# A change to a kernel

A Trainium2 kernel in Tile. Each change is traced through the code before it is run; then its result is given, and at the end why.

## The inputs

From the reference program:

~~~python
kernel_name = 'mk_conv_seq_d2_conv_nhwc256_1bb9ec'
~~~

The reference program's inputs, by name, type and shape:

~~~text
x: float32 [4, 64, 64, 256]
L0_conv_Wq: float32 [256, 32]
L0_conv_bq: float32 [32]
L0_conv_Wk: float32 [256, 32]
L0_conv_bk: float32 [32]
L0_conv_Wv: float32 [256, 256]
L0_conv_bv: float32 [256]
L0_conv_gamma: float32 []
L1_conv_w_perc: float32 [768, 1, 3, 3]
L1_conv_b_perc: float32 [768]
L1_conv_w_up1: float32 [512, 768, 1, 1]
L1_conv_b_up1: float32 [512]
L1_conv_w_up2: float32 [256, 512, 1, 1]
L1_conv_b_up2: float32 [256]
L1_conv_w_qkv: float32 [768, 256]
L1_conv_b_qkv: float32 [768]
~~~

## The kernel

This version passes the check below. Parts that the changes do not touch are left out, as marked.

~~~python
from contextlib import ExitStack
from itertools import chain
import concourse.bass as bass
import concourse.tile as tile
from concourse import mybir
from concourse.masks import make_identity
from concourse._compat import with_exitstack
F32 = mybir.dt.float32
AF = mybir.ActivationFunctionType
ALU = mybir.AluOpType
AX = mybir.AxisListType
PSUM = bass.MemoryType.PSUM
P = 128
B, H, W, C = 4, 64, 64, 256
N = H * W
CQK = C // 8
CH = C // P
HP, WP = H + 2, W + 2
NB = 512
RB = NB // W
NBLK = N // NB
NT = N // P
TPB = NB // P
TAPS = 9
KR, KW = 4, W // 2
HALO = KR // 2
QR, QW = KR + 2, KW + 1
UP = KR // 2 + 1
MULT = 3
NPC = MULT * CH
HID = 2 * C
NHC = HID // P
NEG = -1.0e30
GRP = P // CQK
NG = NT // GRP
NSLOT = B * NBLK
WATCH_MAX = 1.0e22
LAG_PERC, LAG_HID, LAG_ATT = 2, 3, 5
# ... lines 39 to 58 left out
):
    nc = tc.nc
    const = ctx.enter_context(tc.tile_pool(name="const", bufs=1))
    def loaded(src, name, shape=None, queue=None):
        t = const.tile(list(shape or src.shape), F32, tag=name, name=name)
        (queue or nc.sync).dma_start(out=t, in_=src)
        return t
    ones = const.tile([P, P], F32, tag="ones", name="ones")
    watched = const.tile([P, NB], F32, tag="watched", name="watched")
    bad = const.tile([P, 1], mybir.dt.int32, tag="bad", name="bad")
    def unshifted():
        fctx = ExitStack()
        pool = fctx.enter_context(tc.tile_pool(name="fast", bufs=1))
        psum = fctx.enter_context(tc.tile_pool(name="fastp", bufs=1, space=PSUM))
        def tile_of(shape, tag, name, bufs=1):
            return pool.tile(shape, F32, tag=tag, name=name, bufs=bufs)
        def bank(tag, name):
            return psum.tile([P, NB], F32, tag=tag, name=name, bufs=2)
        turns = ["m"]
        def job_bank(name):
            turns.append(turns.pop(0))
            return bank("m", name) if turns[-1] == "m" else turns[-1]
        xp = pool.tile([P, CH, HP * WP], F32, tag="xp", name="xp")
        xv = xp.rearrange("p c (h w) -> p c h w", w=WP)
        def renew(slot, cs=slice(0, CH)):
            b, g = divmod(slot, NBLK)
            at = slice((1 + g * RB) * WP, (1 + (g + 1) * RB) * WP)
            nc.sync.dma_start(out=xp[:, cs, at], in_=x[b, :, cs, at])
        wqk = pool.tile([P, CH, 2, CQK], F32, tag="wqk", name="wqk")
        nc.scalar.dma_start(out=wqk, in_=w_qk)
# ... lines 89 to 94 left out
        bqk2 = pool.tile([P, 1], F32, tag="bqk2", name="bqk2")
# ... lines 96 to 100 left out
        renew(3)
        nc.gpsimd.memset(ones, 1.0)
        nc.gpsimd.memset(watched, 0.0)
        for c in range(CH):
            nc.gpsimd.memset(xp[:, c, 0:WP], 0.0)
            nc.gpsimd.memset(xp[:, c, (HP - 1) * WP :], 0.0)
        near = pool.tile([P, 2, QR, QW], F32, tag="near", name="near")
# ... lines 108 to 120 left out
        ident = pool.tile([P, P], F32, tag="ident", name="ident")
        make_identity(nc, ident)
        def watch(values):
            nc.gpsimd.tensor_tensor(watched, watched, values, ALU.add)
        queries, keys, values, staged = {}, {}, {}, {}
# ... lines 126 to 152 left out
        def project_qk(s):
# ... lines 154 to 161 left out
            st = tile_of([P, NB], "st", f"st_{s}")
# ... lines 163 to 169 left out
            for r in range(2):
# ... lines 171 to 178 left out
                if s + r:
                    nc.sync.dma_start(
                        out=packed[:, bass.ts(s + r, NB)], in_=st[at : at + CQK, :]
                    )
        def project_v(s, pair, tag="m"):
            xc = staged[s]
            if pair == 0:
                values[s] = tile_of([P, TPB, C], "v", f"v_{s}", NBLK + 1)
            ps = bank(tag, f"v_{s}_{pair}")
            for i in range(2):
                for kin in range(CH):
                    nc.tensor.matmul(
                        ps[:, i * C : (i + 1) * C],
                        lhsT=xc[:, kin, bass.ts(2 * pair + i, P)], rhs=wv[:, kin, :],
                        start=(kin == 0), stop=(kin == CH - 1),
                    )
            nc.vector.tensor_tensor(
                values[s][:, 2 * pair : 2 * pair + 2, :],
                ps.rearrange("p (t c) -> p t c", c=C),
                bv.unsqueeze(1).to_broadcast([P, 2, C]),
                ALU.add,
            )
        def projections(s):
            pair = [lambda: project_qk(s)] if s % 2 == 0 else []
            return pair + [lambda: project_v(s, 0), lambda: project_v(s, 1)]
        def spread_queries(s):
            queries[s] = tile_of([P, NB], "qa", f"qa_{s}", 2)
            for j in range(GRP):
                nc.sync.dma_start(
                    out=queries[s][j * CQK : (j + 1) * CQK, :],
                    in_=packed[:, bass.ts(s, NB)],
                )
        energies, weights, sums, accs = {}, {}, {}, {}
        def energy(s, G):
            e = psum.tile([P, GRP, NB], F32, tag="e", name=f"e_{s}_{G}", bufs=1)
            key = keys[s - s % NBLK + G]
            for j in range(GRP):
                rows = slice(j * CQK, (j + 1) * CQK)
                nc.tensor.matmul(
                    e[:, j, :], lhsT=key[rows, :], rhs=queries[s][rows, :],
                    start=True, stop=True,
                )
            energies[s, G] = e
        def weight(s, G, half):
            p = tile_of([P, 2, NB], "p", f"p_{s}_{G}_{half}", 3)
            nc.scalar.activation(p, energies[s, G][:, 2 * half : 2 * half + 2, :], AF.Exp)
            weights[s, G, half] = p
        def product(s, G, half):
            p = weights[s, G, half]
            first = G == 0 and half == 0
            if first:
                accs[s] = [bank("acc", f"acc_{s}_{c}") for c in range(CH)]
            v = values[s - s % NBLK + G]
            for i in range(2):
# ... lines 233 to 238 left out
        def add_up(s, G, half):
            p = weights[s, G, half]
            if G == 0 and half == 0:
                sums[s] = tile_of([P, 2, NB], "den", f"den_{s}")
                nc.vector.tensor_copy(sums[s], p)
                return
            den = sums[s]
            nc.vector.tensor_tensor(den, den, p, ALU.add)
            if G == NG - 1 and half == 1:
                nc.vector.tensor_tensor(den[:, 0, :], den[:, 0, :], den[:, 1, :], ALU.add)
        def finish(s, parts=((0, RB),)):
            g = s % NBLK
            den, acc = sums.pop(s), accs.pop(s)
            dps = bank("m", f"dps_{s}")
            nc.tensor.matmul(dps, lhsT=ones, rhs=den[:, 0, :], start=True, stop=True)
            rden = tile_of([P, NB], "rden", f"rden_{s}", 2)
            os = [tile_of([P, NB], "o", f"o_{s}_{c}", 3) for c in range(CH)]
            for r0, r1 in parts:
                n = slice(r0 * W, r1 * W)
                nc.vector.reciprocal(rden[:, n], dps[:, n])
                for c, o in enumerate(os):
                    nc.vector.scalar_tensor_tensor(
                        o[:, n], acc[c][:, n], gam[:, 0:1], rden[:, n], ALU.mult, ALU.mult
                    )
                for c, o in enumerate(os):
                    dst = xv[:, c, 1 + g * RB + r0 : 1 + g * RB + r1, 1 : 1 + W]
                    nc.vector.tensor_tensor(
                        dst, o[:, n].rearrange("p (h w) -> p h w", w=W), dst, ALU.add
                    )
                if r1 == RB:
                    watch(den[:, 0, :])
                    watch(rden)
                    for o in os:
                        watch(o)
                yield
        percs, hids, hs = {}, {}, {}
        NPERC = NPC + 3
        def spare(name):
            return tile_of([P, TPB, C], "v", name, NBLK + 1).rearrange(
                "p (a t) c -> p a (t c)", a=2
            )
        def perceive(s, parts):
            g = s % NBLK
            ahead = s >= NSLOT - LAG_PERC
            percs.setdefault(s, {})
            def begin(i):
                if not ahead:
                    perc = tile_of([P, NB], "perc", f"perc_{s}_{i}", NPERC)
                else:
                    if i % 2 == 0:
                        percs[s, i] = spare(f"perc_{s}_{i}")
                    perc = percs[s, i - i % 2][:, i % 2, :]
                percs[s][i] = perc
                tap_of(i, 0, 0, RB)
            def tap_of(i, tap, r0, r1):
                half, j = divmod(i, MULT)
                dy, dx = divmod(tap, 3)
                acc = percs[s][i].rearrange("p (h w) -> p h w", w=W)[:, r0:r1, :]
                win = xv[:, half, g * RB + dy + r0 : g * RB + dy + r1, dx : dx + W]
                wt = wperc[:, half, j, tap : tap + 1]
                if tap == 0:
                    nc.scalar.activation(
                        acc, win, AF.Identity, bias=bperc[:, half, j : j + 1], scale=wt
                    )
                else:
                    nc.vector.scalar_tensor_tensor(acc, win, wt, acc, ALU.mult, ALU.add)
            for i, taps, r0, r1 in parts:
                if taps[0] == 0:
                    if i not in percs[s]:
                        begin(i)
                    if ahead and i + 1 < NPC:
                        begin(i + 1)
                for tap in taps:
                    if tap > 0:
                        tap_of(i, tap, r0, r1)
                        yield
        whole = [(i, range(TAPS), 0, RB) for i in range(NPC)]
        LOW = TAPS - 3
# ... lines 317 to 320 left out
        lower = [(i, range(LOW, TAPS), RB - 1, RB) for i in range(NPC)]
        def hidden(s, d):
            if d == 0:
                hids[s] = tile_of([P, NHC, NB], "hid", f"hid_{s}")
            ps = job_bank(f"hid_{s}_{d}")
            for i in range(NPC):
                nc.tensor.matmul(
                    ps, lhsT=wup1[:, i, bass.ts(d, P)], rhs=percs[s][i],
                    start=(i == 0), stop=(i == NPC - 1),
                )
            nc.scalar.activation(hids[s][:, d, :], ps, AF.Gelu, bias=bup1[:, d : d + 1])
        def below(s):
            hs[s] = tile_of([P, CH, 2, HALO + RB, KW], "h", f"h_{s}", 3)
            if s == 0:
                nc.vector.memset(hs[s][:, :, :, :HALO, :], 0.0)
            else:
                nc.scalar.copy(hs[s][:, :, :, :HALO, :], hs[s - 1][:, :, :, RB:, :])
            if s == NSLOT:
                nc.vector.memset(hs[s][:, :, :, HALO : 2 * HALO, :], 0.0)
        def pixels(s, c):
            return hs[s][:, c, :, HALO:, :].rearrange("p a h w -> p h a w")
        def update(s, c):
            g = s % NBLK
            if c == 0:
                below(s)
            ps = job_bank(f"dx_{s}_{c}")
            for d in range(NHC):
                nc.tensor.matmul(
# ... lines 349 to 351 left out
            for half in range(2):
                cols = slice(half * KW, (half + 1) * KW)
                nc.vector.scalar_tensor_tensor(
# ... lines 355 to 357 left out
                    xv[:, c, 1 + g * RB : 1 + (g + 1) * RB, 1 + cols.start : 1 + cols.stop],
                    ALU.add, ALU.add,
                )
        guides, lvs, near_ws, lsums, lrdens, pads, spares, results = [], {}, {}, {}, {}, {}, {}, {}
        wg = pool.tile([P, CH, C], F32, tag="wg", name="wg")
        small = pool.tile([P, 2 * CH + 1], F32, tag="small", name="small")
        bg, wc, bc = small[:, :CH], small[:, CH : 2 * CH], small[0:1, 2 * CH :]
        def combine_steps():
            names, ws, turned = ("wq", "wk"), [], []
            for i, name in enumerate(names):
                w = tile_of([P, CH, C], "perc", f"{name}_in", NPERC)
                nc.sync.dma_start(out=w, in_=w_qkv[:, :, i * C : (i + 1) * C])
                ws.append(w)
            yield
            for name, w in zip(names, ws):
                t = tile_of([P, CH, C], "perc", f"{name}_turned", NPERC)
                ps = job_bank(f"{name}_turning")
                for d in range(CH):
                    for kin in range(CH):
# ... lines 377 to 380 left out
                nc.vector.tensor_copy(t, ps.rearrange("p (d c) -> p d c", c=C))
                turned.append(t)
                yield
            wq, wk = turned
            ps = job_bank("wg")
# ... lines 386 to 410 left out
            nc.vector.tensor_copy(small[:, : 2 * CH], ps[:, : 2 * CH])
            nc.vector.tensor_scalar(bc, ps[0:1, 4:5], -(C**-0.5), None, ALU.mult)
            yield
        def guide(s, i):
            if s == 0 and i == 0:
                guides.append(tile_of([P, CH, UP + RB, W], "lq", "lq"))
                nc.vector.memset(guides[0][:, :, :UP, :], 0.0)
            elif i == 0:
                nc.scalar.copy(guides[0][:, :, :UP, :], guides[0][:, :, RB:, :])
            ps = job_bank(f"g_{s}_{i}")
            for kin in range(CH):
                nc.tensor.matmul(
# ... lines 423 to 425 left out
            nc.scalar.activation(
                guides[0][:, i, UP:, :].rearrange("p h w -> p (h w)"), ps, AF.Identity,
                bias=bg[:, i : i + 1],
            )
        def border(s):
            g = s % NBLK
            ps = job_bank(f"c_{s}")
            row = {0: 0, NBLK - 1: RB - 1}.get(g)
            n_side = 2 * RB
            parts = [
                (slice(half * RB, (half + 1) * RB), lambda h, half=half: h[:, :, half, half * (KW - 1)])
                for half in range(2)
            ]
            if row is not None:
                parts.append((slice(n_side, n_side + W), lambda h: h[:, row]))
            for to, of in parts:
                for kin in range(CH):
                    nc.tensor.matmul(
                        ps[0:1, to], lhsT=wc[:, kin : kin + 1], rhs=of(pixels(s, kin)),
                        start=(kin == 0), stop=(kin == CH - 1),
                    )
            n = parts[-1][0].stop
            if s < NSLOT - 1:
                pad = tile_of([1, 2 * RB + W], "pad", f"pad_{s}")
            else:
                pads["last"] = tile_of([P, NB], "st", f"pad_{s}")
                nc.gpsimd.memset(pads["last"], 0.0)
                pad = pads["last"][0:1, : 2 * RB + W]
            nc.scalar.activation(pad[:, :n], ps[0:1, :n], AF.Exp, bias=bc, scale=-(C**-0.5))
            nc.gpsimd.tensor_scalar(pad[:, :n], pad[:, :n], 3.0, None, ALU.mult)
            pads[s] = pad
            if s == NSLOT - 1:
                ends = both(pad)[1][:, 0 : W : W - 1]
                nc.gpsimd.tensor_scalar(ends, ends, 2.0 / 3.0, None, ALU.mult)
        def keys_of(s, t, half, kin):
            return hs[s][:, kin, half, t * KR : (t + 1) * KR, :].rearrange("p h w -> p (h w)")
        def local_values(s, t):
            ps = job_bank(f"lv_{s}_{t}")
            for half in range(2):
                for kin in range(CH):
# ... lines 466 to 468 left out
                        start=(kin == 0), stop=(kin == CH - 1),
                    )
            for half in range(2):
                if s < NSLOT:
                    lvs[s, t, half] = tile_of([P, C], "lv", f"lv_{s}_{t}_{half}", 8)
                else:
                    if not half:
                        pair = spare(f"lv_{s}")
                    lvs[s, t, half] = pair[:, half, :C]
                lv = lvs[s, t, half]
                nc.vector.tensor_tensor(lv, ps[:, half * C : (half + 1) * C], blv, ALU.add)
                if s >= NSLOT - 1:
                    square = tile_of([P, 2, NB], "den", f"lv_{s}_{t}_{half}_2")[:, 0, :C]
                    nc.gpsimd.tensor_tensor(square, lv, lv, ALU.mult)
                    nc.gpsimd.tensor_tensor(watched[:, :C], watched[:, :C], square, ALU.add)
        def pieces(s):
            return (
                ((s, 0), slice(0, 3), slice(3, 6)),
                ((s, 1), slice(1, 7), slice(0, 6)),
                ((s + 1, 0), slice(5, 8), slice(0, 3)),
            )
        def columns(half):
            return slice(half * (KW - 1), half * (KW - 1) + QW)
        def scores(s, half):
            g = s % NBLK
            ps = job_bank(f"s_{s}_{half}")
            tiles, rows, top = (2, QR, 0) if s < NSLOT else (1, UP, RB)
            n = tiles * rows * QW
            for t in range(tiles):
                for kin in range(CH):
                    nc.tensor.matmul(
                        ps[:, t * QR * QW : t * QR * QW + rows * QW].rearrange(
                            "p (h w) -> p h w", w=QW
                        ),
                        lhsT=keys_of(s, t, half, kin),
                        rhs=guides[0][:, kin, top + t * KR : top + t * KR + rows, columns(half)],
                        start=(kin == 0), stop=(kin == CH - 1),
                    )
            if s < NSLOT - 1:
                p = tile_of([P, 2 * QR * QW], f"lp{half}", f"lp_{s}_{half}", 2)
            else:
                if not half:
                    spares[s] = spare(f"lp_{s}")
                p = spares[s][:, half, : 2 * QR * QW]
            near_ws[s, half] = p.rearrange("p (t h w) -> p t h w", t=2, w=QW)
            nc.scalar.activation(p[:, :n], ps[:, :n], AF.Exp, scale=C**-0.5)
            engine = nc.vector if s >= NSLOT - 2 else nc.gpsimd
            pv = p[:, :n].rearrange("p (t n) -> p t n", t=tiles)
            mask = near[:, half, :rows, :].rearrange("p h w -> p (h w)")
            engine.tensor_tensor(
                pv, pv, mask.unsqueeze(1).to_broadcast([P, tiles, rows * QW]), ALU.mult
            )
            if g == 0:
                nc.gpsimd.memset(p[P // 2 :, : UP * QW], 0.0)
                if s < NSLOT:
                    nc.gpsimd.memset(p[: P // 2, UP * QW : QR * QW], 0.0)
            if s >= NSLOT - 1:
                nc.gpsimd.tensor_tensor(watched[:, :n], watched[:, :n], p[:, :n], ALU.add)
        def both(pad):
            side, line = pad[:, : 2 * RB], pad[:, 2 * RB : 2 * RB + W]
            return side.rearrange("p (w h) -> p h w", w=2), line
        def local_sum(s):
            g = s % NBLK
            t = tile_of([P, NB], "lsum", f"lsum_{s}")
            tv = t.rearrange("p (h w) -> p h w", w=W)
            engine = nc.vector if s >= NSLOT - 2 else nc.gpsimd
            engine.memset(t, 0.0)
            for half in range(2):
                for (block, t_), rows, of in pieces(s):
                    to = tv[:, rows, columns(half)]
                    engine.tensor_tensor(to, to, near_ws[block, half][:, t_, of, :], ALU.add)
            one = t[0:1, :].rearrange("p (h w) -> p h w", w=W)
            side, line = both(pads.pop(s))
            edge = one[:, :, 0 : W : W - 1]
            nc.gpsimd.tensor_tensor(edge, edge, side, ALU.add)
            for at, row in ((0, 0), (NBLK - 1, RB - 1)):
                if g == at:
                    ends = line[:, 0 : W : W - 1]
                    nc.gpsimd.tensor_scalar(ends, ends, 2.0 / 3.0, None, ALU.mult)
                    nc.gpsimd.tensor_tensor(one[:, row, :], one[:, row, :], line, ALU.add)
            watch(t)
            lsums[s] = t
        def local_denominator(s):
            ps = job_bank(f"ld_{s}")
            if s < NSLOT - 1:
                nc.tensor.matmul(ps, lhsT=ones, rhs=lsums.pop(s), start=True, stop=True)
            else:
                pv = ps.rearrange("p (h w) -> p h w", w=W)
                side, line = both(pads["last"])
                todo = [
                    (pv[:, rows, columns(half)], near_ws[block, half][:, t, of, :])
                    for half in range(2) for (block, t), rows, of in pieces(s)
                ]
                todo += [(pv[:, :, 0 : W : W - 1], side), (pv[:, RB - 1, :], line)]
                for i, (to, p) in enumerate(todo):
                    nc.tensor.matmul(
                        to, lhsT=ones, rhs=p, start=(i == 0), stop=(i == len(todo) - 1),
                        skip_group_check=True,
                    )
            lrdens[s] = tile_of([P, NB], "rden", f"lrden_{s}", 2)
            nc.vector.reciprocal(lrdens[s], ps)
            watch(lrdens[s])
        def local_product(s, c):
            b, g = divmod(s, NBLK)
            ps = job_bank(f"lo_{s}_{c}")
            pv = ps.rearrange("p (h w) -> p h w", w=W)
            todo = [(half, *piece) for half in range(2) for piece in pieces(s)]
            for i, (half, (block, t), rows, of) in enumerate(todo):
                nc.tensor.matmul(
                    pv[:, rows, columns(half)],
                    lhsT=lvs[block, t, half][:, bass.ts(c, P)],
                    rhs=near_ws[block, half][:, t, of, :],
                    start=(i == 0), stop=(i == len(todo) - 1), skip_group_check=True,
                )
            o = tile_of([P, NB], "o", f"lo_{s}_{c}", 3)
            nc.vector.tensor_tensor(o, ps, lrdens[s], ALU.mult)
            if s < NSLOT - 1:
                watch(o)
            engine, res = nc.gpsimd, o
            if s >= NSLOT - 2:
                if c == 0:
                    results[s] = tile_of([P, CH, NB], "xc", f"res_{s}", 2)
                engine, res = nc.vector, results[s][:, c, :]
            ov, rv = (t.rearrange("p (h a w) -> p h a w", a=2, w=KW) for t in (o, res))
            engine.tensor_tensor(rv, ov, pixels(s, c), ALU.add)
            nc.sync.dma_start(out=out[b, :, c, bass.ts(g, NB)], in_=res)
        def job(f, s, *args, n=NSLOT):
            return [lambda: f(s, *args)] if 0 <= s < n else []
        fetch(0)
        fetch(1)
        project_v(0, 0, "acc")
        project_qk(0)
        project_v(0, 1, "acc")
        for i in range(4, NBLK):
            renew(i)
# ... lines 604 to 614 left out
        wlv = pool.tile([P, CH, C], F32, tag="wlv", name="wlv")
        combine = combine_steps()
        def early(s):
            fetch(s)
            fetch(s + 1)
            project_qk(s)
# ... lines 621 to 623 left out
        for slot in range(NSLOT):
# ... lines 625 to 664 left out
            for point in range(points):
# ... lines 666 to 684 left out
                while stepped < min(n_steps, -(-(point + 1) * n_steps // (points - 2))):
                    next(conv, None)
                    stepped += 1
                if slot == 0 and point == NG:
                    next(combine)
                    blqk = loaded(b_lqk, "blqk")
                    wperc = loaded(w_perc, "wperc")
# ... lines 692 to 703 left out
            for _ in conv:
                pass
            if slot < NSLOT - 1:
                next(finish(slot))
        spread = psum.tile([P, GRP, NB], F32, tag="e", name="spread", bufs=1)
        turns[:] = [spread[:, 0], spread[:, 1], "m", spread[:, 2], spread[:, 3], "m"]
        last = NSLOT - 1
        conv = perceive(last, whole)
        def run(*jobs):
            for f, s, *args, steps in jobs:
                f(s, *args)
                for _ in range(steps):
                    next(conv, None)
        finishing = finish(last, ((0, 1), (1, RB)))
        next(finishing)
        run((guide, last - 2, 0, 0), (guide, last - 2, 1, 0))
        for _ in perceive(last - 1, lower):
            pass
        next(finishing)
        run(
            (scores, last - 2, 0, 1), (scores, last - 2, 1, 1), (local_sum, last - 3, 0),
            (hidden, last - 1, 0, 6), (hidden, last - 1, 1, 6), (local_denominator, last - 3, 0),
            (hidden, last - 1, 2, 6), (local_product, last - 3, 0, 1), (hidden, last - 1, 3, 6),
            (local_product, last - 3, 1, 1), (border, last - 2, 0), (update, last - 1, 0, 4),
            (update, last - 1, 1, 4), (local_values, last - 1, 0, 2), (guide, last - 1, 0, 2),
            (local_values, last - 1, 1, 2), (guide, last - 1, 1, 2), (scores, last - 1, 0, 2),
            (scores, last - 1, 1, 2), (local_sum, last - 2, 0),
        )
        for _ in conv:
            pass
        run(
            (hidden, last, 0, 0), (hidden, last, 1, 0), (local_denominator, last - 2, 0),
            (hidden, last, 2, 0), (local_product, last - 2, 0, 0), (hidden, last, 3, 0),
            (local_product, last - 2, 1, 0), (border, last - 1, 0), (update, last, 0, 0),
            (update, last, 1, 0), (below, NSLOT, 0), (local_values, last, 0, 0),
            (guide, last, 0, 0), (local_values, last, 1, 0), (guide, last, 1, 0),
            (local_values, NSLOT, 0, 0), (border, last, 0),
            (scores, last, 0, 0), (scores, last, 1, 0), (local_sum, last - 1, 0),
            (scores, NSLOT, 0, 0), (scores, NSLOT, 1, 0), (local_denominator, last - 1, 0),
            (local_product, last - 1, 0, 0), (local_product, last - 1, 1, 0),
            (local_denominator, last, 0), (local_product, last, 0, 0), (local_product, last, 1, 0),
        )
        good = tile_of([P, 3], "good", "good")
        nc.vector.tensor_reduce(good[:, 0:1], watched, axis=AX.X, op=ALU.add)
        nc.vector.tensor_scalar(good[:, 1:2], good[:, 0:1], -WATCH_MAX, None, ALU.is_ge)
        nc.vector.scalar_tensor_tensor(
            good[:, 2:3], good[:, 0:1], WATCH_MAX, good[:, 1:2], ALU.is_le, ALU.mult
        )
        ps = bank("m", "good_sum")
        nc.tensor.matmul(ps[:, :1], lhsT=ones, rhs=good[:, 2:3], start=True, stop=True)
        nc.vector.tensor_scalar(bad, ps[:, :1], P - 0.5, None, ALU.is_lt)
        fctx.close()
        return wv, bv, gam, wperc, bperc, wup1, bup1, wup2, bup2, blqk, blv
    def shifted():
        sctx = ExitStack()
        own = sctx.enter_context(tc.tile_pool(name="own", bufs=1))
        xpool = sctx.enter_context(tc.tile_pool(name="x", bufs=2))
        ps_acc = sctx.enter_context(tc.tile_pool(name="ps_acc", bufs=4, space=PSUM))
        ps_e = sctx.enter_context(tc.tile_pool(name="ps_e", bufs=2, space=PSUM))
        ps_m = sctx.enter_context(tc.tile_pool(name="ps_m", bufs=2, space=PSUM))
        def bank(pool, tag, name):
            return pool.tile([P, NB], F32, tag=tag, name=name)
        def load_x(b):
            t = xpool.tile([P, CH, HP * WP], F32, tag="xp", name=f"xps_{b}")
            nc.sync.dma_start(out=t, in_=x[b])
            return t
        wqk = own.tile([P, CH, 2, CQK], F32, tag="wqk", name="wqk")
        nc.scalar.dma_start(out=wqk, in_=w_qk)
        wqkv = own.tile([P, CH, 3 * C], F32, tag="wqkv", name="wqkv")
        nc.scalar.dma_start(out=wqkv, in_=w_qkv)
        bqk = own.tile([CQK, 2], F32, tag="bqk", name="bqk")
        nc.scalar.dma_start(out=bqk, in_=b_qk)
        ident = own.tile([P, P], F32, tag="ident", name="ident")
        make_identity(nc, ident)
        zrow = own.tile([P, WP], F32, tag="zrow", name="zrow")
        nc.gpsimd.memset(zrow, 0.0)
        mask = own.tile([P, 4, WP], F32, tag="mask", name="mask")
        nc.gpsimd.memset(mask, 0.0)
        for half in range(2):
# ... lines 783 to 792 left out
        def layer0_shifted(b, xp, pool, ppool):
            xv = xp.rearrange("p c (h w) -> p c h w", w=WP)
            def tokens(kin, row, rows):
                return xv[:, kin, 1 + row : 1 + row + rows, 1 : 1 + W]
            qa = pool.tile([CQK + 1, N], F32, tag="qa", name=f"qas_{b}")
            ka = pool.tile([CQK + 1, N], F32, tag="ka", name=f"kas_{b}")
            v = pool.tile([P, NT, C], F32, tag="v", name=f"vs_{b}")
            nc.gpsimd.memset(ka[CQK : CQK + 1, :], 1.0)
            for g in range(NBLK):
                cols = bass.ts(g, NB)
                xc = ppool.tile([P, CH, NB], F32, tag="xc", name=f"xcs_{b}_{g}", bufs=2)
# ... lines 804 to 834 left out
            def max_step(g, step):
                i, chunk = divmod(step, NBLK)
                if step == 0:
                    maxes[g] = ppool.tile(
# ... lines 839 to 848 left out
            def max_end(g):
                nmx = ppool.tile([P, TPB], F32, tag="nmx", name=f"nmxs_{b}_{g}", bufs=2)
                nc.vector.reduce_max(nmx, maxes.pop(g), axis=AX.X, negate=True)
                ps = bank(ps_m, "m", f"mrows_{b}_{g}")
                for i in range(TPB):
                    nc.tensor.transpose(ps[:1, bass.ts(i, P)], nmx[:, i : i + 1], ident)
                nc.scalar.copy(qa[CQK : CQK + 1, bass.ts(g, NB)], ps[:1, :])
# ... lines 856 to 858 left out
            for g in range(NBLK):
                acc = [bank(ps_acc, "acc", f"accs_{b}_{g}_{c}") for c in range(CH)]
                den = ppool.tile([P, NB], F32, tag="den", name=f"dens_{b}_{g}", bufs=2)
                for m in range(NT):
# ... lines 863 to 867 left out
                    p = ppool.tile([P, NB], F32, tag="p", name=f"ps_{b}_{g}_{m}", bufs=4)
# ... lines 869 to 884 left out
                rden = ppool.tile([P, NB], F32, tag="rden", name=f"rdens_{b}_{g}", bufs=1)
                nc.vector.reciprocal(rden, dps)
                for c in range(CH):
                    o = ppool.tile([P, NB], F32, tag="o", name=f"os_{b}_{g}_{c}", bufs=2)
# ... lines 889 to 895 left out
        def layer1_shifted(b, xp, pool):
            xv = xp.rearrange("p c (h w) -> p c h w", w=WP)
            hs, qs, ks, vbs, vas = {}, {}, {}, {}, {}
            def pointwise(k):
                perc = pool.tile([P, NPC, NB], F32, tag="perc", name=f"percs_{b}_{k}", bufs=2)
# ... lines 901 to 915 left out
                hid = pool.tile([P, NHC, NB], F32, tag="hid", name=f"hids_{b}_{k}", bufs=2)
# ... lines 917 to 924 left out
                h = pool.tile([P, CH, NB], F32, tag="h", name=f"hs_{b}_{k}", bufs=3)
# ... lines 926 to 940 left out
            def project(k):
                h = hs[k]
                q = pool.tile([P, CH, NB], F32, tag="q", name=f"qs_{b}_{k}", bufs=2)
                kk = pool.tile([P, CH, RB, WP], F32, tag="k", name=f"ks_{b}_{k}", bufs=3)
# ... lines 945 to 959 left out
                vb = pool.tile([P, TPB, C], F32, tag="vb", name=f"vbs_{b}_{k}", bufs=3)
# ... lines 961 to 977 left out
            def outer_values(k):
                va = pool.tile([P, TPB, C], F32, tag="va", name=f"vas_{b}_{k}", bufs=1)
# ... lines 980 to 991 left out
            def local_attention(k):
                va, vb, q = outer_values(k), vbs[k], qs[k]
                oT = [bank(ps_acc, "acc", f"oTs_{b}_{k}_{c}") for c in range(CH)]
                for t in range(TPB):
# ... lines 996 to 1012 left out
                    sm = pool.tile([P, 4 * WP], F32, tag="sm", name=f"sms_{b}_{k}_{t}", bufs=2)
# ... lines 1014 to 1017 left out
                    nmx = pool.tile([P, 1], F32, tag="nm1", name=f"nm1s_{b}_{k}_{t}", bufs=2)
                    nc.vector.reduce_max(nmx, sm, axis=AX.X, negate=True)
                    pe = pool.tile([P, 4, WP], F32, tag="pe", name=f"pes_{b}_{k}_{t}", bufs=2)
                    den = pool.tile([P, 1], F32, tag="den1", name=f"den1s_{b}_{k}_{t}", bufs=2)
# ... lines 1022 to 1024 left out
                    rden = pool.tile([P, 1], F32, tag="rd1", name=f"rd1s_{b}_{k}_{t}", bufs=2)
                    nc.vector.reciprocal(rden, den)
                    pn = pool.tile([P, 4, W], F32, tag="pn", name=f"pns_{b}_{k}_{t}", bufs=2)
# ... lines 1028 to 1035 left out
                    pTs = pool.tile([P, 2, P], F32, tag="pTs", name=f"pTss_{b}_{k}_{t}", bufs=2)
# ... lines 1037 to 1044 left out
                o = pool.tile([P, CH, NB], F32, tag="o1", name=f"o1s_{b}_{k}", bufs=2)
# ... lines 1046 to 1055 left out
        for b in range(B):
# ... lines 1057 to 1059 left out
            with tc.tile_pool(name=f"l0_{b}", bufs=1) as pool, tc.tile_pool(
# ... lines 1061 to 1063 left out
            with tc.tile_pool(name=f"l1_{b}", bufs=2) as pool:
# ... lines 1065 to 1070 left out
def kernel(**inputs):
# ... lines 1072 to 1075 left out
    def on_partitions(w):
        return w.reshape(-1, P, *w.shape[1:]).swapaxes(0, 1)
# ... lines 1078 to 1099 left out
    for name, v in laid.items():
        v = np.ascontiguousarray(v)
        arrays[f"in_{name}"] = v
        args.append(
            nc.dram_tensor(f"in_{name}", v.shape, mybir.dt.from_np(v.dtype), kind="ExternalInput").ap()
        )
    args.append(nc.dram_tensor("out_0", (B, P, CH, N), F32, kind="ExternalOutput").ap())
# ... lines 1107 to 1112 left out
~~~

## The check

Each version is built for the chip and then run in the instruction-level simulator with its race detector on. The run must end, and the outputs must be finite and agree with the reference within bounds. A version can fail by a data race, a semaphore race, a deadlock, NaN or inf, wrong values, a read of memory that it has not written, or a refusal by the build. The simulator fills memory that was never written with NaN and refuses most reads of bytes that still belong to an earlier tile. Tile gives a tile its slot at its first write; tiles of one tag take their slots in the order in which the code first writes them, while other ready work may be reordered; a deadlock over slots is found when the kernel is built.

## Change 1, to the kernel above

~~~diff
--- before.py
+++ after.py
@@ -70,6 +70,8 @@
         fctx = ExitStack()
         pool = fctx.enter_context(tc.tile_pool(name="fast", bufs=1))
         psum = fctx.enter_context(tc.tile_pool(name="fastp", bufs=1, space=PSUM))
+        ectx = ExitStack()
+        epsum = ectx.enter_context(tc.tile_pool(name="faste", bufs=1, space=PSUM))
         def tile_of(shape, tag, name, bufs=1):
             return pool.tile(shape, F32, tag=tag, name=name, bufs=bufs)
         def bank(tag, name):
@@ -77,7 +79,7 @@
         turns = ["m"]
         def job_bank(name):
             turns.append(turns.pop(0))
-            return bank("m", name) if turns[-1] == "m" else turns[-1]
+            return bank("m", name) if turns[-1] == "m" else turns[-1](name)
         xp = pool.tile([P, CH, HP * WP], F32, tag="xp", name="xp")
         xv = xp.rearrange("p c (h w) -> p c h w", w=WP)
         def renew(slot, cs=slice(0, CH)):
@@ -210,7 +212,7 @@
                 )
         energies, weights, sums, accs = {}, {}, {}, {}
         def energy(s, G):
-            e = psum.tile([P, GRP, NB], F32, tag="e", name=f"e_{s}_{G}", bufs=1)
+            e = epsum.tile([P, GRP, NB], F32, tag="e", name=f"e_{s}_{G}", bufs=1)
             key = keys[s - s % NBLK + G]
             for j in range(GRP):
                 rows = slice(j * CQK, (j + 1) * CQK)
@@ -265,12 +267,15 @@
                     nc.vector.tensor_tensor(
                         dst, o[:, n].rearrange("p (h w) -> p h w", w=W), dst, ALU.add
                     )
-                if r1 == RB:
-                    watch(den[:, 0, :])
-                    watch(rden)
-                    for o in os:
-                        watch(o)
+                if r1 < RB:
+                    yield
+            watch(den[:, 0, :])
+            if len(parts) > 1:
                 yield
+            watch(rden)
+            for o in os:
+                watch(o)
+            yield
         percs, hids, hs = {}, {}, {}
         NPERC = NPC + 3
         def spare(name):
@@ -358,7 +363,7 @@
                     xv[:, c, 1 + g * RB : 1 + (g + 1) * RB, 1 + cols.start : 1 + cols.stop],
                     ALU.add, ALU.add,
                 )
-        guides, lvs, near_ws, lsums, lrdens, pads, spares, results = [], {}, {}, {}, {}, {}, {}, {}
+        guides, lvs, near_ws, lsums, lrdens, spares, results, totals = [], {}, {}, {}, {}, {}, {}, {}
         wg = pool.tile([P, CH, C], F32, tag="wg", name="wg")
         small = pool.tile([P, 2 * CH + 1], F32, tag="small", name="small")
         bg, wc, bc = small[:, :CH], small[:, CH : 2 * CH], small[0:1, 2 * CH :]
@@ -427,10 +432,16 @@
                 guides[0][:, i, UP:, :].rearrange("p h w -> p (h w)"), ps, AF.Identity,
                 bias=bg[:, i : i + 1],
             )
+        pad = pool.tile([P, 2 * RB + W], F32, tag="pad", name="pad")
+        nc.vector.memset(pad, 0.0)
+        pad_side = pad[:, : 2 * RB].rearrange("p (w h) -> p h w", w=2)
+        pad_line = pad[:, 2 * RB :]
+        DIRECT = NSLOT - LAG_HID - 1
+        def edge_row(s):
+            return {0: 0, NBLK - 1: RB - 1}.get(s % NBLK)
         def border(s):
-            g = s % NBLK
             ps = job_bank(f"c_{s}")
-            row = {0: 0, NBLK - 1: RB - 1}.get(g)
+            row = edge_row(s)
             n_side = 2 * RB
             parts = [
                 (slice(half * RB, (half + 1) * RB), lambda h, half=half: h[:, :, half, half * (KW - 1)])
@@ -445,17 +456,11 @@
                         start=(kin == 0), stop=(kin == CH - 1),
                     )
             n = parts[-1][0].stop
-            if s < NSLOT - 1:
-                pad = tile_of([1, 2 * RB + W], "pad", f"pad_{s}")
-            else:
-                pads["last"] = tile_of([P, NB], "st", f"pad_{s}")
-                nc.gpsimd.memset(pads["last"], 0.0)
-                pad = pads["last"][0:1, : 2 * RB + W]
-            nc.scalar.activation(pad[:, :n], ps[0:1, :n], AF.Exp, bias=bc, scale=-(C**-0.5))
-            nc.gpsimd.tensor_scalar(pad[:, :n], pad[:, :n], 3.0, None, ALU.mult)
-            pads[s] = pad
-            if s == NSLOT - 1:
-                ends = both(pad)[1][:, 0 : W : W - 1]
+            one = pad[0:1, :]
+            nc.scalar.activation(one[:, :n], ps[0:1, :n], AF.Exp, bias=bc, scale=-(C**-0.5))
+            nc.gpsimd.tensor_scalar(one[:, :n], one[:, :n], 3.0, None, ALU.mult)
+            if row is not None:
+                ends = one[:, n_side : n : W - 1]
                 nc.gpsimd.tensor_scalar(ends, ends, 2.0 / 3.0, None, ALU.mult)
         def keys_of(s, t, half, kin):
             return hs[s][:, kin, half, t * KR : (t + 1) * KR, :].rearrange("p h w -> p (h w)")
@@ -522,52 +527,50 @@
                 nc.gpsimd.memset(p[P // 2 :, : UP * QW], 0.0)
                 if s < NSLOT:
                     nc.gpsimd.memset(p[: P // 2, UP * QW : QR * QW], 0.0)
-            if s >= NSLOT - 1:
+            if s >= DIRECT:
                 nc.gpsimd.tensor_tensor(watched[:, :n], watched[:, :n], p[:, :n], ALU.add)
-        def both(pad):
-            side, line = pad[:, : 2 * RB], pad[:, 2 * RB : 2 * RB + W]
-            return side.rearrange("p (w h) -> p h w", w=2), line
         def local_sum(s):
-            g = s % NBLK
             t = tile_of([P, NB], "lsum", f"lsum_{s}")
             tv = t.rearrange("p (h w) -> p h w", w=W)
-            engine = nc.vector if s >= NSLOT - 2 else nc.gpsimd
-            engine.memset(t, 0.0)
+            nc.gpsimd.memset(t, 0.0)
             for half in range(2):
                 for (block, t_), rows, of in pieces(s):
                     to = tv[:, rows, columns(half)]
-                    engine.tensor_tensor(to, to, near_ws[block, half][:, t_, of, :], ALU.add)
+                    nc.gpsimd.tensor_tensor(to, to, near_ws[block, half][:, t_, of, :], ALU.add)
             one = t[0:1, :].rearrange("p (h w) -> p h w", w=W)
-            side, line = both(pads.pop(s))
             edge = one[:, :, 0 : W : W - 1]
-            nc.gpsimd.tensor_tensor(edge, edge, side, ALU.add)
-            for at, row in ((0, 0), (NBLK - 1, RB - 1)):
-                if g == at:
-                    ends = line[:, 0 : W : W - 1]
-                    nc.gpsimd.tensor_scalar(ends, ends, 2.0 / 3.0, None, ALU.mult)
-                    nc.gpsimd.tensor_tensor(one[:, row, :], one[:, row, :], line, ALU.add)
+            nc.gpsimd.tensor_tensor(edge, edge, pad_side[0:1], ALU.add)
+            row = edge_row(s)
+            if row is not None:
+                nc.gpsimd.tensor_tensor(one[:, row, :], one[:, row, :], pad_line[0:1], ALU.add)
             watch(t)
             lsums[s] = t
+        def local_total(s):
+            ps = bank("acc", f"ld_{s}") if s >= DIRECT else job_bank(f"ld_{s}")
+            totals[s] = ps
+            if s < DIRECT:
+                nc.tensor.matmul(ps, lhsT=ones, rhs=lsums.pop(s), start=True, stop=True)
+                return
+            pv = ps.rearrange("p (h w) -> p h w", w=W)
+            todo = [
+                (pv[:, rows, columns(half)], near_ws[block, half][:, t, of, :])
+                for half in range(2) for (block, t), rows, of in pieces(s)
+            ]
+            todo.append((pv[:, :, 0 : W : W - 1], pad_side))
+            if edge_row(s) is not None:
+                todo.append((pv[:, edge_row(s), :], pad_line))
+            for i, (to, p) in enumerate(todo):
+                nc.tensor.matmul(
+                    to, lhsT=ones, rhs=p, start=(i == 0), stop=(i == len(todo) - 1),
+                    skip_group_check=True,
+                )
+        def local_reciprocal(s):
+            lrdens[s] = tile_of([P, NB], "rden", f"lrden_{s}", 2)
+            nc.vector.reciprocal(lrdens[s], totals.pop(s))
+            watch(lrdens[s])
         def local_denominator(s):
-            ps = job_bank(f"ld_{s}")
-            if s < NSLOT - 1:
-                nc.tensor.matmul(ps, lhsT=ones, rhs=lsums.pop(s), start=True, stop=True)
-            else:
-                pv = ps.rearrange("p (h w) -> p h w", w=W)
-                side, line = both(pads["last"])
-                todo = [
-                    (pv[:, rows, columns(half)], near_ws[block, half][:, t, of, :])
-                    for half in range(2) for (block, t), rows, of in pieces(s)
-                ]
-                todo += [(pv[:, :, 0 : W : W - 1], side), (pv[:, RB - 1, :], line)]
-                for i, (to, p) in enumerate(todo):
-                    nc.tensor.matmul(
-                        to, lhsT=ones, rhs=p, start=(i == 0), stop=(i == len(todo) - 1),
-                        skip_group_check=True,
-                    )
-            lrdens[s] = tile_of([P, NB], "rden", f"lrden_{s}", 2)
-            nc.vector.reciprocal(lrdens[s], ps)
-            watch(lrdens[s])
+            local_total(s)
+            local_reciprocal(s)
         def local_product(s, c):
             b, g = divmod(s, NBLK)
             ps = job_bank(f"lo_{s}_{c}")
@@ -585,7 +588,7 @@
             if s < NSLOT - 1:
                 watch(o)
             engine, res = nc.gpsimd, o
-            if s >= NSLOT - 2:
+            if s >= DIRECT:
                 if c == 0:
                     results[s] = tile_of([P, CH, NB], "xc", f"res_{s}", 2)
                 engine, res = nc.vector, results[s][:, c, :]
@@ -705,8 +708,11 @@
                 pass
             if slot < NSLOT - 1:
                 next(finish(slot))
-        spread = psum.tile([P, GRP, NB], F32, tag="e", name="spread", bufs=1)
-        turns[:] = [spread[:, 0], spread[:, 1], "m", spread[:, 2], spread[:, 3], "m"]
+        ectx.close()
+        spread = fctx.enter_context(tc.tile_pool(name="fasts", bufs=1, space=PSUM))
+        def spread_bank(name):
+            return spread.tile([P, NB], F32, tag="s", name=name, bufs=GRP)
+        turns[:] = [spread_bank, spread_bank, "m"]
         last = NSLOT - 1
         conv = perceive(last, whole)
         def run(*jobs):
@@ -721,27 +727,30 @@
             pass
         next(finishing)
         run(
-            (scores, last - 2, 0, 1), (scores, last - 2, 1, 1), (local_sum, last - 3, 0),
-            (hidden, last - 1, 0, 6), (hidden, last - 1, 1, 6), (local_denominator, last - 3, 0),
-            (hidden, last - 1, 2, 6), (local_product, last - 3, 0, 1), (hidden, last - 1, 3, 6),
-            (local_product, last - 3, 1, 1), (border, last - 2, 0), (update, last - 1, 0, 4),
-            (update, last - 1, 1, 4), (local_values, last - 1, 0, 2), (guide, last - 1, 0, 2),
-            (local_values, last - 1, 1, 2), (guide, last - 1, 1, 2), (scores, last - 1, 0, 2),
-            (scores, last - 1, 1, 2), (local_sum, last - 2, 0),
+            (scores, last - 2, 0, 0), (scores, last - 2, 1, 0),
+            (hidden, last - 1, 0, 6), (hidden, last - 1, 1, 6), (hidden, last - 1, 2, 6),
+            (local_total, last - 3, 0), (border, last - 2, 0), (hidden, last - 1, 3, 6),
+            (update, last - 1, 0, 4), (update, last - 1, 1, 4), (local_values, last - 1, 0, 2),
+            (guide, last - 1, 0, 2), (local_values, last - 1, 1, 2), (guide, last - 1, 1, 2),
+            (scores, last - 1, 0, 2), (scores, last - 1, 1, 2), (local_total, last - 2, 0),
+            (border, last - 1, 0),
         )
         for _ in conv:
             pass
+        next(finishing)
         run(
-            (hidden, last, 0, 0), (hidden, last, 1, 0), (local_denominator, last - 2, 0),
-            (hidden, last, 2, 0), (local_product, last - 2, 0, 0), (hidden, last, 3, 0),
-            (local_product, last - 2, 1, 0), (border, last - 1, 0), (update, last, 0, 0),
-            (update, last, 1, 0), (below, NSLOT, 0), (local_values, last, 0, 0),
-            (guide, last, 0, 0), (local_values, last, 1, 0), (guide, last, 1, 0),
-            (local_values, NSLOT, 0, 0), (border, last, 0),
-            (scores, last, 0, 0), (scores, last, 1, 0), (local_sum, last - 1, 0),
-            (scores, NSLOT, 0, 0), (scores, NSLOT, 1, 0), (local_denominator, last - 1, 0),
-            (local_product, last - 1, 0, 0), (local_product, last - 1, 1, 0),
-            (local_denominator, last, 0), (local_product, last, 0, 0), (local_product, last, 1, 0),
+            (hidden, last, 0, 0), (local_reciprocal, last - 3, 0), (hidden, last, 1, 0),
+            (local_product, last - 3, 0, 0), (local_product, last - 3, 1, 0),
+            (local_reciprocal, last - 2, 0), (hidden, last, 2, 0),
+            (local_product, last - 2, 0, 0), (hidden, last, 3, 0), (local_product, last - 2, 1, 0),
+            (update, last, 0, 0), (update, last, 1, 0), (below, NSLOT, 0),
+            (local_values, last, 0, 0), (guide, last, 0, 0), (local_values, last, 1, 0),
+            (guide, last, 1, 0), (local_values, NSLOT, 0, 0),
+            (scores, last, 0, 0), (scores, last, 1, 0), (local_total, last - 1, 0),
+            (border, last, 0), (scores, NSLOT, 0, 0), (scores, NSLOT, 1, 0),
+            (local_reciprocal, last - 1, 0), (local_product, last - 1, 0, 0),
+            (local_total, last, 0), (local_reciprocal, last, 0), (local_product, last - 1, 1, 0),
+            (local_product, last, 0, 0), (local_product, last, 1, 0),
         )
         good = tile_of([P, 3], "good", "good")
         nc.vector.tensor_reduce(good[:, 0:1], watched, axis=AX.X, op=ALU.add)
~~~

### Trace

1. The diff, hunk by hunk.
 - A new PSUM pool `faste` under `ectx`, after `fastp`.
 - `job_bank` calls `turns[-1](name)` instead of returning a slice.
 - `energy` takes tag `e` (4 banks) from `epsum`.
 - `finish` moves its watches: `den` before a second yield, `rden` and `o` after it.
 - `pads` goes, `totals` comes.
 - One persistent `pad` [128, 80], zeroed once, replaces tag `pad` and the `st` tile; `edge_row` and `DIRECT` are new.
 - `border` writes row 0 of `pad` and scales the line ends itself.
 - `scores` watches from `DIRECT`; `local_sum` is all on gpsimd.
 - `local_total` and `local_reciprocal` split `local_denominator`; direct slots use tag `acc`.
 - `local_product` uses vector and tag `xc` from `DIRECT`.
 - `ectx.close()`, then pool `fasts`, tag `s`, 4 bufs; `turns` becomes two `s` and one `m`.
 - The two tail `run` lists are reordered, with a third `next(finishing)` between them.

2. PSUM space. `fastp` holds `m` 2 and `acc` 2 banks, and `faste` holds `e` with 4: 8 banks. After `ectx.close()`, `fasts` takes 4 single-bank tiles, 8 again. The pools nest: `faste` was entered after `fastp` and leaves before `fasts` enters. The total fits.

3. `finish`. In the loop `parts=((0, RB),)`, so `r1 < RB` is false, no yield comes early, and one `next` does everything. In the tail the first `next` stops after row 0, the second after `watch(den[:, 0, :])`, the third does `rden` and `o`. Does something take the slots of `rden_31` or `o_31_*` between the second and third? The first run list now has no `local_reciprocal` and no `local_product`, so neither tag is claimed there. The `den` squares of `local_values` begin at s = 31, in the second list. Closed by the order.

4. `pad` contents. NSLOT = 4·8 = 32, `last` = 31, `DIRECT` = 32 - 3 - 1 = 28. Who writes rows 1 to 127 before `rhs=pad_side`? `nc.vector.memset(pad, 0.0)` does, and only `pad[0:1, :]` is written later. The row is None for slots 28, 29, 30 (28 % 8 = 4, 5, 6) and 7 for slot 31, so stale line bytes are not read. `one[:, 16:80:63]` gives columns 16 and 79, the line's two ends, scaled once as before. In the tail the pairs run `local_total(28)`, `border(29)`, `local_total(29)`, `border(30)`, `local_total(30)`, `border(31)`, `local_total(31)`. Every total reads its own border's values. The loop's order is in omitted lines, but the old one-buffer `pad` tag needed the sum of s before the border of s + 1.

5. The direct sum in PSUM. The first matmul has `start=True` over rows 0:3, columns 0:33; the Trainium skill's PSUM page says this clears the bits of the whole bank in the written quadrants, so later ones overwrite fresh columns and add on written ones. Rows 0:3, 1:7, 5:8 with columns 0:33 and 31:64 cover 8 × 64. `ones` and `pad_side` are both on 128 partitions, and shapes [8, 2] match. The arithmetic holds.

6. The reordered tail against slot counts. Which tiles does `local_product(28, c)` still read when it runs in the second list? It reads `lvs[28, ...]`, `lvs[29, 0, ...]`, `near_ws[28, ...]`, `near_ws[29, ...]` and `hs[28]`. Tag `h` has 3 slots; `hs[31]` is created by `update(31, 0)`, after `local_product(28)`, so `h` is safe.

7. Tag `lv`: `tile_of([P, C], "lv", ..., 8)`, with 2 tiles for each of t = 0, 1, so 4 per slot. Slots 28 and 29 fill all 8. `(local_values, last - 1, 0, 2)` is s = 30, below NSLOT, so `lv_30_0_0` needs the place of `lv_28_0_0`. That tile is free only after `local_product(28, 0)` and `(28, 1)`, which are in the second list. In the version before, both stood ahead of `local_values(30)`. Tag `lp0` and `lp1`, 2 slots each, has the same shape: `lp_30_*` needs `lp_28_*`, also read by `local_product(28)`.

8. Can the scheduler escape by issuing `local_product(28)` early? Its matmuls need a bank from `job_bank`, and tiles of one tag are first written in code order. Turns go s, s, m. Counted from the tail's start: `g_29_0` s, `g_29_1` s, `s_29_0` m, `s_29_1` s, `hid_30_0` s, `hid_30_1` m, `hid_30_2` s, `c_29` s, `hid_30_3` m, `dx_30_0` s, `dx_30_1` s, `lv_30_0` m, `g_30_0` s, `lv_30_1` s, `g_30_1` m, `s_30_0` s, `s_30_1` s, `c_30` m, `hid_31_0` s, `hid_31_1` s, `lo_28_0` m, `lo_28_1` s. (`ld_28` and `ld_29` use `acc`.)

9. The two `m` slots then. `lv_30_0` holds one until the vector addition into `lv_30_0_0` and `lv_30_0_1` reads it, and that addition waits for `lv_28_*`. `g_30_1` takes the other and can free it, since the guide's activation has what it needs. `c_30` is next for that one, but `tc.manual_schedule()` keeps PE in written order, and `c_30`'s matmuls stand behind those of `local_total(29)`. Its exponential writes `pad`, after `local_total(29)` has read it, and `local_total(29)` reads `near_ws[30, half]`, that is `lp_30`, which waits for `lp_28`. So `c_30` is not reached. `lo_28_0` is the next `m` tile, and on PE its matmuls stand behind both.

10. The cycle: on PE `local_product(28)` stands behind `local_total(29)`, which needs `lp_30`; `lp_30` needs `lp_28` released, as `lv_30` needs `lv_28`; both need `local_product(28)`. Reordering does not open it, since `tc.manual_schedule()` keeps each engine's instructions in written order. Is a slot count perhaps enlarged in the diff? `lv` stays 8, `lp` stays 2 and `m` stays 2. Nothing breaks the cycle.

11. Remaining places. `acc`: `ld_28` and `ld_29` fill both, and `ld_30` waits for `local_reciprocal(28)`, earlier in code. `xc` and `rden` with 2 slots each go in code order in the second list. New gpsimd operands (`pad`, `t`, `p`) are in SBUF. No second fault appears.

12. Weighing: data and arithmetic hold, but postponing `local_product(28)` past `local_values(30)` and `scores(30)` closes a circle through `lv`, `lp` and PE's written order that no schedule avoids. The expected result is a slot deadlock found at the build.

Verdict before the run: it deadlocks (chance of passing: 4 in 100).

### Result

The version deadlocked.

~~~text
DeadlockException: Deadlock detected!
Tile lv_30_0_0_12732 (needed by I-12733, InstTensorTensor from kernel.py::484) is waiting for a slot of tag 'lv' of pool 'fast' (bufs=8); all of that tag's slots are held by lv_28_0_0_12243, lv_28_0_1_12245, lv_28_1_0_12280, lv_28_1_1_12282, lv_29_0_0_12535, lv_29_0_1_12537, lv_29_1_0_12550, lv_29_1_1_12552.
Tile lp_30_0_12768 (needed by I-12769, InstActivation from kernel.py::519) is waiting for a slot of tag 'lp0' of pool 'fast' (bufs=2); all of that tag's slots are held by lp_28_0_12339, lp_29_0_12610.
If the tiles on a line above must be live at the same time, raise bufs= for their tag or give some of them another tag.
  line 1116, in kernel: with tile.TileContext(nc) as tc:
~~~

## Trying a fix

Steps 7 to 10 found this circle: `lv_30_0_0` waits on tag `lv` (bufs=8, all held by slots 28 and 29), and `lp_30_0` on `lp0` (bufs=2, held by `lp_28_0`, `lp_29_0`). Slot 28's products can be put ahead of `(local_values, last - 1, 0, 2)`; moving them costs no memory.

~~~diff
--- before.py
+++ after.py
@@ -731,4 +731,6 @@
             (hidden, last - 1, 0, 6), (hidden, last - 1, 1, 6), (hidden, last - 1, 2, 6),
             (local_total, last - 3, 0), (border, last - 2, 0), (hidden, last - 1, 3, 6),
+            (local_reciprocal, last - 3, 0),
+            (local_product, last - 3, 0, 0), (local_product, last - 3, 1, 0),
             (update, last - 1, 0, 4), (update, last - 1, 1, 4), (local_values, last - 1, 0, 2),
             (guide, last - 1, 0, 2), (local_values, last - 1, 1, 2), (guide, last - 1, 1, 2),
@@ -740,6 +742,5 @@
         next(finishing)
         run(
-            (hidden, last, 0, 0), (local_reciprocal, last - 3, 0), (hidden, last, 1, 0),
-            (local_product, last - 3, 0, 0), (local_product, last - 3, 1, 0),
+            (hidden, last, 0, 0), (hidden, last, 1, 0),
             (local_reciprocal, last - 2, 0), (hidden, last, 2, 0),
             (local_product, last - 2, 0, 0), (hidden, last, 3, 0), (local_product, last - 2, 1, 0),
~~~

Slot 28 now releases its `lv` and `lp` tiles before slot 30 claims them; slot 29's products already precede `local_values(31)`. New overlap: `rden_31` and `lrden_28` fill both `rden` slots, while `o_31_0` and `o_31_1` leave one `o` slot, which the two slot 28 products use in turn. Slot 29 follows the third `next(finishing)`. The main risk is the persistent `pad` if an unprinted loop line puts a border before the preceding sum. Chance of passing: 85 in 100.

The patched version passed the check.

The pass confirms that the patched order removes the slot cycle for the check, and no second fault showed; the patched version was not run on a chip. The patch cures the fault. It gives up one part of the change: slot 28's reciprocal and products no longer wait until after the rest of `conv` and the third `next(finishing)`. The forecast's `pad` risk rested on left-out loop lines. The two hunks were tested together.

## Why change 1 failed

The rule is Tile's: a tile keeps its slot until its last access, and tiles of one tag are first written in code order. A reader placed in code behind the claim on its slot may still run first, but only if its own output tile can get a place and, under `tc.manual_schedule()`, nothing written ahead of it on its engine has to wait for that claim.

In the passing kernel both `local_product` calls of `last - 3` stood ahead of `local_values` of `last - 1`, which protected the same slot counts.

On a chip. The build stops while the instructions are being ordered, so no program exists and nothing reaches a chip.

The trace in hindsight. The verdict before the run was right. Step 7 decided it, and its counts agree with the message for `lv` and `lp0`; `lp1` is not printed there. Steps 8 to 10 count the `m` banks and add the link through PE's written order. The turn sequence recounts, but the message names no `m` tile, which fits PE's written order, and not the `m` banks, closing the circle. Step 4 on the loop's order and step 9 on the guide's activation rest partly on left-out lines. The trace named no second fault, and the pass of the patched version settles the doubts on `pad`, `acc` and the split sum for the simulator.

To carry over. When a change postpones the last reader of a pool tile past later blocks' first writes, count the tag's slots per block at the new place, and follow whether the reader can be reached on its engine and its own output tile can get a slot while those writes are blocked.
